# A change to a kernel

A Trainium2 kernel in Tile for eight cores. Each change is traced through the code before it is run; then its result is given, and at the end why.

## The inputs

From the reference program:

~~~python
kernel_name = 'mk_seq_postln_d1_jaxref_r8_73e5c8'
~~~

The reference program's inputs, by name, type and shape, before any split over the cores:

~~~text
L0_attn_x: bfloat16 [2, 1024, 256]
L0_attn_w_dkv: bfloat16 [256, 64]
L0_attn_w_kr: bfloat16 [256, 64]
L0_attn_w_uk: bfloat16 [64, 2048]
L0_attn_w_uv: bfloat16 [64, 2048]
L0_attn_w_dq: bfloat16 [256, 192]
L0_attn_w_qr: bfloat16 [192, 1024]
L0_attn_w_uq: bfloat16 [192, 2048]
L0_attn_w_o: bfloat16 [2048, 256]
L0_ffn_w1: bfloat16 [682, 256]
L0_ffn_w3: bfloat16 [682, 256]
L0_ffn_w2: bfloat16 [256, 682]
~~~

## The kernel

This version passes the check below.

~~~python
import numpy as np
import ml_dtypes
from contextlib import ExitStack
import concourse.bass as bass
import concourse.tile as tile
from concourse import mybir
BF = mybir.dt.bfloat16
HF = mybir.dt.float16
F32 = mybir.dt.float32
ACT = mybir.ActivationFunctionType
ALU = mybir.AluOpType
AX = mybir.AxisListType
S = 1024
D = 256
TOK = 256
HID = 682
HS = 86
SHIFT = 70.0
SCALE = float(1.0 / np.sqrt(np.float32(192.0)))
EPS = 1e-5
R_LO = float(np.exp(-80.0))
R_HI = float(np.exp(70.0))
BIAS = -SHIFT
ALL8 = ("core_a", "core_b", "hbm")
def input_shard_spec():
    return {
        "L0_attn_x": ("core_a", None, None),
        "L0_attn_w_uq": (None, ALL8),
        "L0_attn_w_uk": (None, ALL8),
        "L0_attn_w_uv": (None, ALL8),
        "L0_attn_w_o": (ALL8, None),
        "L0_ffn_w2": (ALL8, None),
    }
def _tables():
    inv = 1.0 / 10000.0 ** (np.arange(0, 64, 2, dtype=np.float32) / 64.0)
    ang = np.arange(S, dtype=np.float32)[:, None] * inv[None, :].astype(np.float32)
    cc = np.repeat(np.cos(ang).T, 2, axis=0)
    ss = np.repeat(np.sin(ang).T, 2, axis=0)
    ss[0::2] *= -1.0
    full = np.stack([np.concatenate([cc, cc]), np.concatenate([ss, ss])], axis=1)
    keys = np.concatenate([full[0:64, 0], full[0:64, 1]], axis=0)
    return np.ascontiguousarray(full).astype(np.float16), np.ascontiguousarray(keys).astype(np.float16)
def kernel(tc: tile.TileContext, ins: dict, outs: list) -> None:
    nc = tc.nc
    x = ins["L0_attn_x"]
    g = lambda n: ins["L0_attn_" + n]
    f = lambda n: ins["L0_ffn_" + n]
    out = outs[0]
    groups = [list(range(8))]
    full_np, keys_np = _tables()
    table = nc.inline_tensor(full_np, name="rope_tab")
    ktable = nc.inline_tensor(keys_np, name="rope_keys")
    eye_h = nc.inline_tensor(np.eye(128, dtype=np.float16), name="eye_h")
    eye_b = nc.inline_tensor(np.eye(128, dtype=ml_dtypes.bfloat16), name="eye_b")
    mk = np.ones((8, 128), np.float32)
    mk[7, 0:6] = 0.0
    mask_t = nc.inline_tensor(mk, name="mask_t")
    with ExitStack() as es:
        cp = es.enter_context(tc.sbuf_pool(name="const", bufs=1))
        wp = es.enter_context(tc.sbuf_pool(name="work", bufs=2))
        qp = es.enter_context(tc.sbuf_pool(name="qp", bufs=4))
        ppool = es.enter_context(tc.sbuf_pool(name="pt", bufs=5))
        psS = es.enter_context(tc.psum_pool(name="psS", bufs=2))
        psB = es.enter_context(tc.psum_pool(name="psB", bufs=1))
        xb = [cp.tile([128, 4, 256], BF, name=f"xb{i}") for i in range(2)]
        eyeb = cp.tile([128, 128], BF, name="eyeb")
        eyeh = cp.tile([128, 128], HF, name="eyeh")
        wuqs = cp.tile([96, 2, 256], BF, name="wuqs")
        wuks = cp.tile([64, 256], BF, name="wuks")
        wk = cp.tile([128, 2, 128], BF, name="wk")
        wdq = cp.tile([128, 2, 192], BF, name="wdq")
        kt = cp.tile([128, S], HF, name="kt")
        qt = cp.tile([128, 2, TOK], HF, name="qt")
        cols = ((0, 256), (256, 640), (640, 1024))
        wqr = [cp.tile([96, 2, hi - lo], BF, name=f"wqr{lo}") for lo, hi in cols]
        wqrs = [cp.tile([96, 2, hi - lo], BF, name=f"wqrs{lo}") for lo, hi in cols]
        wuvs = cp.tile([64, 256], BF, name="wuvs")
        wos = cp.tile([128, 2, 256], BF, name="wos")
        w13 = cp.tile([HS, 2, 256], BF, name="w13")
        w2s = cp.tile([32, 688], BF, name="w2s")
        xo = cp.tile([128, 2, 256], BF, name="xo")
        mask = cp.tile([128, 1], F32, name="mask")
        nc.sync.dma_start(out=xb[0][:], in_=x[0, 0:512].rearrange("(t p) d -> p t d", p=128))
        nc.scalar.dma_start(out=eyeb[:], in_=eye_b[:, :])
        nc.sync.dma_start(out=xb[1][:], in_=x[0, 512:1024].rearrange("(t p) d -> p t d", p=128))
        nc.scalar.dma_start(out=wuqs[:], in_=g("w_uq").rearrange("(r p) n -> p r n", p=96))
        nc.scalar.dma_start(out=wuks[:], in_=g("w_uk")[:, :])
        nc.sync.dma_start(out=wk[:, :, 0:64], in_=g("w_kr").rearrange("(c p) n -> p c n", p=128))
        nc.scalar.dma_start(out=wdq[:], in_=g("w_dq").rearrange("(c p) n -> p c n", p=128))
        nc.sync.dma_start(out=wk[:, :, 64:128], in_=g("w_dkv").rearrange("(c p) n -> p c n", p=128))
        nc.sync.dma_start(out=wqr[0][:], in_=g("w_qr")[:, 0:256].rearrange("(r p) n -> p r n", p=96))
        nc.sync.dma_start(out=kt[:, 0:512], in_=ktable[:, 0:512])
        nc.sync.dma_start(out=kt[:, 512:1024], in_=ktable[:, 512:1024])
        pid = nc.sync.partition_id()
        off = (pid % 4) * TOK
        nc.sync.dma_start(out=qt[:], in_=table[:, :, bass.ds(off, TOK)])
        hoff = nc.s_assert_within(pid * HS - (pid // 7) * 6, 0, HID - HS,
                                  skip_runtime_bounds_check_because="pid <= 7, and pid // 7 takes the last slice back to HID - HS")
        nc.sync.dma_start(out=wqr[1][:], in_=g("w_qr")[:, 256:640].rearrange("(r p) n -> p r n", p=96))
        nc.gpsimd.memset(w2s[:, 602:608], 0.0)
        for i, n in enumerate(("w1", "w3")):
            nc.sync.dma_start(out=w13[:, i, :], in_=f(n)[bass.ds(hoff, HS), :])
        nc.sync.dma_start(out=wqr[2][:], in_=g("w_qr")[:, 640:1024].rearrange("(r p) n -> p r n", p=96))
        nc.sync.dma_start(out=w2s[:, 0:602], in_=f("w2")[:, 0:602])
        nc.sync.dma_start(out=w2s[:, 608:688], in_=f("w2")[:, 602:682])
        nc.sync.dma_start(out=mask[:], in_=mask_t[bass.ds(pid, 1), :].rearrange("a p -> p a"))
        nc.sync.dma_start(out=wuvs[:], in_=g("w_uv")[:, :])
        nc.sync.dma_start(out=wos[:], in_=g("w_o").rearrange("(h p) n -> p h n", p=128))
        nc.sync.dma_start(out=eyeh[:], in_=eye_h[:, :])
        nc.sync.dma_start(out=xo[:], in_=x[0, bass.ds(off, TOK), :].rearrange("(t p) d -> p t d", p=128))
        mhalf = cp.tile([128, 1], F32, name="mhalf")
        nc.gpsimd.memset(mhalf[:], -0.5)
        ones = cp.tile([128, 128], F32, name="ones")
        nc.gpsimd.memset(ones[:], 1.0)
        z = cp.tile([128, 512], BF, name="z")
        nc.vector.memset(z[:], 0.0)
        warm = cp.tile([128, 1], F32, name="warm")
        nc.scalar.activation(warm[:], mhalf[:], ACT.Exp)
        es.enter_context(tc.manual_schedule(engines={mybir.EngineType.PE, mybir.EngineType.Activation, mybir.EngineType.DVE, mybir.EngineType.Pool}))
        def s_tile(dt=F32):
            return psS.tile([128, 2, 512], dt, name="ps_s")
        def bank(tag, shape, dt=F32):
            return psB.tile(shape, dt, name="ps_" + tag)
        def keep_warm(n, tag):
            zp = bank(tag, [128, 512])
            for _ in range(n):
                nc.tensor.matmul(zp[:], z[:, 0:128], z[:], start=True, stop=True)
        keep_warm(8, "C")
        pid_pe = nc.tensor.partition_id()
        off_pe = (pid_pe % 4) * TOK
        def swap(dst, src, eng):
            d = dst.rearrange("p (i two) -> p i two", two=2)
            v = src.rearrange("p (i two) -> p i two", two=2)
            for b in range(2):
                eng.tensor_copy(d[:, :, b], v[:, :, 1 - b])
        wks = cp.tile([128, 2, 128], BF, name="wks")
        for c in range(2):
            nc.gpsimd.tensor_copy(wks[:, c, 0:64], wk[:, c, 0:64])
            swap(wks[:, c, 64:128], wk[:, c, 0:64], nc.gpsimd)
        def swap_qr(i):
            for r in range(2):
                swap(wqrs[i][:, r], wqr[i][:, r], nc.gpsimd)
        swap_qr(0)
        wqk_all = cp.tile([96, 8, 256], HF, name="wqk_all")
        wvo_all = cp.tile([128, 8, 256], HF, name="wvo_all")
        wqk_own = cp.tile([96, 256], HF, name="wqk_own")
        tT = cp.tile([128, 512], BF, name="tT")
        xT = cp.tile([128, 2, S], BF, name="xT")
        def x_t(n):
            for c in range(2):
                p = s_tile(BF)[:, 0, :] if n == 0 else bank("AO"[c], [128, 512], BF)[:]
                for t in range(4):
                    nc.tensor.transpose(p[:, t * 128:(t + 1) * 128], xb[n][:, t, c * 128:(c + 1) * 128], eyeb[:])
                (nc.scalar.copy if c else nc.vector.tensor_copy)(xT[:, c, n * 512:(n + 1) * 512], p)
        x_t(0)
        p = bank("L", [128, 512], BF)
        for h in range(2):
            for r in range(2):
                nc.tensor.transpose(p[:, h * 192 + r * 96:h * 192 + r * 96 + 96], wuqs[:, r, h * 128:(h + 1) * 128], eyeb[0:96, 0:96])
        for h in range(2):
            nc.tensor.transpose(p[:, 384 + h * 64:448 + h * 64], wuks[:, h * 128:(h + 1) * 128], eyeb[0:64, 0:64])
        nc.vector.tensor_copy(tT[:], p[:])
        x_t(1)
        p = bank("L", [96, 2, 128])
        for h in range(2):
            for r in range(2):
                nc.tensor.matmul(p[:, r, h * 64:h * 64 + 64], tT[:, h * 192 + r * 96:h * 192 + r * 96 + 96],
                                 tT[:, 384 + h * 64:448 + h * 64], start=True, stop=True)
        nc.vector.tensor_copy(wqk_own[:], p[:].rearrange("p r n -> p (r n)"))
        with tc.collective(replica_groups=groups, shared_outs=[wqk_all[:]], sems=1) as cc:
            inc = cc.remote_dma_broadcast_einops(wqk_all[:], wqk_own[:], remote_sem=cc.sems[0], repeat="R p f -> S p R f")
            cc.wait_inc(cc.sems[0], inc, acquire=[wqk_all[:]])
        swap_qr(1)
        swap_qr(2)
        kn = cp.tile([128, S], HF, name="kn")
        pk = [s_tile()[:, 0, :] for _ in range(2)]
        for n in range(2):
            for c in range(2):
                nc.tensor.matmul(pk[n], wks[:, c, :], xT[:, c, n * 512:(n + 1) * 512], start=c == 0, stop=c == 1)
        ta = wp.tile([128, S], HF, name="kta")
        def rope_k(n):
            c = slice(n * 512, (n + 1) * 512)
            nc.vector.tensor_tensor(out=ta[:, c], in0=pk[n], in1=kt[:, c], op=ALU.mult)
            nc.vector.tensor_tensor(out=kn[0:64, c], in0=ta[0:64, c], in1=ta[64:128, c], op=ALU.add)
        rope_k(0)
        rope_k(1)
        cq = cp.tile([96, 2, TOK], HF, name="cq")
        pc = bank("A", [96, 2, 256])
        for m in range(2):
            for c in range(2):
                nc.tensor.matmul(pc[:, m, :], wdq[:, c, m * 96:m * 96 + 96], xT[:, c, bass.ds(off_pe, TOK)], start=c == 0, stop=c == 1)
        nc.scalar.copy(cq[:], pc[:])
        pl = [bank(t, [128, 512])[:] for t in "OC"]
        for n in range(2):
            for c in range(2):
                nc.tensor.matmul(pl[n], wk[:, c, :], xT[:, c, n * 512:(n + 1) * 512], start=c == 0, stop=c == 1)
            nc.scalar.copy(kn[64:128, n * 512:(n + 1) * 512], pl[n][64:128])
        v1 = cp.tile([128, 8, 65], HF, name="v1")
        nc.gpsimd.memset(v1[:, :, 64:65], 1.0)
        def values():
            pv = bank("C", [128, 8, 64])
            for t in range(8):
                for c in range(2):
                    nc.tensor.matmul(pv[:, t, :], xT[:, c, t * 128:(t + 1) * 128], wk[:, c, 64:128], start=c == 0, stop=c == 1)
            nc.scalar.copy(v1[:, :, 0:64], pv[:])
        qh = [cp.tile([128, 2, 2, 128], HF, name=f"qh{j}") for j in range(8)]
        def rope_q(j, tag="A"):
            part_j = 0 if j < 2 else 1 if j < 5 else 2
            lo = j * 128 - cols[part_j][0]
            ab = bank(tag, [128, 2, 256])
            for k, w in enumerate((wqr[part_j], wqrs[part_j])):
                for r in range(2):
                    nc.tensor.matmul(ab[:, k, :], w[:, r, lo:lo + 128], cq[:, r, :], start=r == 0, stop=r == 1)
            if j == 3:
                src = qp.tile([128, 2, 256], HF, name="qab")
                nc.scalar.copy(src[:], ab[:])
            else:
                src = ab
            tq = qp.tile([128, 2, 256], HF, name="qta")
            nc.vector.tensor_tensor(out=tq[:], in0=src[:], in1=qt[:], op=ALU.mult)
            for i in range(2):
                t = tq[i * 64:i * 64 + 64].rearrange("p k (b q) -> p k b q", b=2)
                (nc.vector if j < 2 else nc.gpsimd).tensor_tensor(out=qh[j][0:64, :, i, :], in0=t[:, 0], in1=t[:, 1], op=ALU.add)
        partners = {}
        def rope_mm(j, copy):
            part_j = 1 if j < 5 else 2
            lo = j * 128 - cols[part_j][0]
            a = bank("A", [128, 256])
            for r in range(2):
                nc.tensor.matmul(a[:], wqr[part_j][:, r, lo:lo + 128], cq[:, r, :], start=r == 0, stop=r == 1)
            ab = qp.tile([128, 2, 256], HF, name="qab")
            copy(ab[:, 0], a[:])
            for i in range(2):
                nc.sync.dma_start(out=ab[i::2, 1], in_=ab[1 - i::2, 0])
            partners[j] = ab
        def rope_fin(j):
            tq = qp.tile([128, 2, 256], HF, name="qta")
            nc.vector.tensor_tensor(out=tq[:], in0=partners[j][:], in1=qt[:], op=ALU.mult)
            for i in range(2):
                t = tq[i * 64:i * 64 + 64].rearrange("p k (b q) -> p k b q", b=2)
                nc.gpsimd.tensor_tensor(out=qh[j][0:64, :, i, :], in0=t[:, 0], in1=t[:, 1], op=ALU.add)
        def lat_q(j, tag="L"):
            pq = bank(tag, [128, 2, 128])
            for r in range(2):
                nc.tensor.matmul(pq[:], wqk_all[:, j, r * 128:(r + 1) * 128], cq[:, r, :], start=r == 0, stop=r == 1)
            copy = nc.scalar.copy if j < 1 else nc.vector.tensor_copy
            for i in range(2):
                copy(qh[j][64:128, :, i, :], pq[i * 64:i * 64 + 64])
        olat = [cp.tile([128, 8, 2, 64], HF, name=f"olat{b}") for b in range(2)]
        rsum = cp.tile([128, 2, 8, 2], F32, name="rsum")
        pts, pos, accs, oTs = {}, {}, {}, {}
        def chunk(i):
            return i // 16, (i // 2) % 8, i % 2
        def scores(i):
            b, j, kh = chunk(i)
            ps = psS.tile([128, 4, 256], F32, name="ps_s")
            for kb in range(4):
                kk = (kh * 4 + kb) * 128
                nc.tensor.matmul(ps[:, kb, :], kn[:, kk:kk + 128], qh[j][:, b].rearrange("p i q -> p (i q)"), start=True, stop=True)
            pt = ppool.tile([128, 4, 2, 128], BF, name="ptile")
            nc.scalar.activation(pt[:].rearrange("p k i q -> p k (i q)"), ps[:], ACT.Exp, bias=BIAS, scale=SCALE)
            pts[i] = pt
        def pv(i):
            b, j, kh = chunk(i)
            if kh == 0:
                pos[0] = bank("A" if i == 30 else "O", [128, 2, 65])
            po = pos[0]
            pt = pts.pop(i)
            for u in range(2):
                for kb in range(4):
                    nc.tensor.matmul(po[:, u, :], pt[:, kb, u, :], v1[:, kh * 4 + kb, :], start=kh == 0 and kb == 0 and u == 0, stop=kh == 1 and kb == 3 and u == 1)
            if kh == 1:
                normalize(po, b, j)
        def normalize(po, b, j):
            l = rsum[:, b, j, :]
            nc.vector.reciprocal(l, po[:, :, 64])
            nc.vector.tensor_tensor(out=olat[b][:, j], in0=po[:, :, 0:64], in1=l.unsqueeze(2).to_broadcast([128, 2, 64]), op=ALU.mult)
        def o_t(b, js, tag):
            p = bank(tag, [128, len(js), 128], HF)
            for u, j in enumerate(js):
                nc.tensor.transpose(p[:, u, :], olat[b][:, j].rearrange("p h l -> p (h l)"), eyeh[:])
            oT = wp.tile([128, len(js), 128], HF, name=f"oT{len(js)}")
            nc.vector.tensor_copy(oT[:], p[:])
            for u, j in enumerate(js):
                oTs[b, j] = oT[:, u, :]
        def proj(b, js):
            if js[0] == 0:
                accs[b] = bank("C", [128, 256])
                nc.tensor.matmul(accs[b][:], eyeb[:], xo[:, b, :], start=True, stop=False)
            for j in js:
                nc.tensor.matmul(accs[b][:], oTs.pop((b, j)), wvo_all[:, j, :], start=False, stop=j == 7)
        sc = cp.tile([128, 8], F32, name="sc")
        neg = cp.tile([128, 3], F32, name="neg")
        part = cp.tile([128, 3], F32, name="part")
        part_all = cp.tile([128, 8, 3], F32, name="part_all")
        up_own = cp.tile([128, 344], BF, name="up_own")
        up_all = cp.tile([128, 8, 344], BF, name="up_all")
        dn_own = cp.tile([128, 192], BF, name="dn_own")
        dn_all = cp.tile([128, 8, 192], BF, name="dn_all")
        nc.gpsimd.memset(dn_own[:, 160:192], 0.0)
        w13T = cp.tile([128, 4, 768], BF, name="w13T")
        nc.gpsimd.memset(w13T[:, :, 688:768], 0.0)
        wuvT = cp.tile([128, 128], BF, name="wuvT")
        wvo_own = cp.tile([128, 256], HF, name="wvo_own")
        q13 = cp.tile([HS, 2, 256], BF, name="q13")
        q2 = cp.tile([32, 688], BF, name="q2")
        def gather(dst, src):
            with tc.collective(replica_groups=groups, shared_outs=[dst[:]], sems=1) as cc:
                inc = cc.remote_dma_broadcast_einops(dst[:], src[:], remote_sem=cc.sems[0], repeat="R p f -> S p R f")
                cc.wait_inc(cc.sems[0], inc, acquire=[dst[:]])
        nc.gpsimd.memset(part[:], 0.0)
        def abs_sum(i):
            src, n = ((w13[:, 0, :], HS), (w13[:, 1, :], HS), (w2s[:], 32))[i]
            with nc.allow_low_precision(reason="fp32 sums"):
                nc.vector.tensor_reduce(part[0:n, i:i + 1], src, axis=AX.X, op=ALU.add, apply_absolute_value=True)
            if i == 2:
                nc.gpsimd.tensor_scalar(out=part[:, 0:2], in0=part[:, 0:2], scalar1=mask[:, 0:1], scalar2=None, op0=ALU.mult)
                gather(part_all, part)
        def wvo_a():
            p = bank("C", [128, 128], BF)
            for h in range(2):
                nc.tensor.transpose(p[:, h * 64:h * 64 + 64], wuvs[:, h * 128:(h + 1) * 128], eyeb[0:64, 0:64])
            nc.vector.tensor_copy(wuvT[:], p[:])
        def wvo_b():
            p = bank("C", [128, 256])
            for h in range(2):
                nc.tensor.matmul(p[h * 64:h * 64 + 64, :], wuvT[:, h * 64:h * 64 + 64], wos[:, h, :], start=True, stop=True)
            nc.vector.tensor_copy(wvo_own[:], p[:])
            gather(wvo_all, wvo_own)
        tot = cp.tile([128, 3], F32, name="tot")
        def totals():
            nc.vector.tensor_reduce(tot[:], part_all[:].rearrange("p r k -> p k r"), axis=AX.X, op=ALU.add)
        def scales():
            p3 = bank("C", [128, 3])
            nc.tensor.matmul(p3[:], ones[:], tot[:], start=True, stop=True)
            nc.vector.tensor_scalar(out=sc[:, 0:3], in0=p3[:], scalar1=1.0 / (HID * D), scalar2=None, op0=ALU.mult)
            nc.vector.tensor_scalar(out=sc[:, 3:6], in0=sc[:, 0:3], scalar1=0.5, scalar2=None, op0=ALU.mult)
            nc.vector.tensor_scalar(out=neg[:], in0=sc[:, 0:3], scalar1=-0.5, scalar2=None, op0=ALU.mult)
            nc.vector.tensor_tensor(out=sc[:, 6:7], in0=sc[:, 0:1], in1=sc[:, 1:2], op=ALU.mult)
            nc.vector.tensor_tensor(out=sc[:, 6:7], in0=sc[:, 6:7], in1=sc[:, 5:6], op=ALU.mult)
        los = [cp.tile([128, n], BF, name=f"lo{i}") for i, n in enumerate((256, 256, 688))]
        his = [cp.tile([128, n], BF, name=f"hi{i}") for i, n in enumerate((256, 256, 688))]
        q_ops = ((w13[:, 0, :], q13[:, 0, :], HS), (w13[:, 1, :], q13[:, 1, :], HS), (w2s[:], q2[:], 32))
        def quant(i, step):
            src, dst, n = q_ops[i]
            lo, hi = los[i][0:n], his[i][0:n]
            if step == 0:
                nc.vector.tensor_scalar(out=lo, in0=src, scalar1=neg[0:n, i:i + 1], scalar2=None, op0=ALU.is_lt)
            elif step == 1:
                nc.vector.tensor_scalar(out=hi, in0=src, scalar1=sc[0:n, 3 + i:4 + i], scalar2=None, op0=ALU.is_gt)
            else:
                nc.vector.tensor_tensor(out=dst, in0=hi, in1=lo, op=ALU.subtract)
        def ffn_a():
            p = bank("L", [128, 4, HS], BF)
            for i in range(2):
                for c in range(2):
                    nc.tensor.transpose(p[:, c * 2 + i, :], q13[:, i, c * 128:(c + 1) * 128], eyeb[0:HS, 0:HS])
            nc.vector.tensor_copy(up_own[:], p[:].rearrange("p a b -> p (a b)"))
            gather(up_all, up_own)
            for a in range(4):
                nc.gpsimd.tensor_copy(w13T[:, a, 0:688].rearrange("p (r h) -> p r h", r=8), up_all[:, :, a * HS:(a + 1) * HS])
        def ffn_b():
            p = bank("L", [128, 6, 32], BF)
            for k in range(6):
                m = min(128, 688 - k * 128)
                nc.tensor.transpose(p[0:m, k, :], q2[:, k * 128:k * 128 + m], eyeb[0:32, 0:32])
            nc.vector.tensor_copy(dn_own[:, 0:160], p[:, 0:5, :].rearrange("p a b -> p (a b)"))
            nc.vector.tensor_copy(dn_own[0:48, 160:192], p[0:48, 5, :])
            gather(dn_all, dn_own)
        epsb = cp.tile([128, 1], F32, name="epsb")
        nc.gpsimd.memset(epsb[:], EPS)
        def act_table(func):
            junk = wp.tile([128, 1], F32, name="junk")
            nc.scalar.activation(junk[:], ones[:, 0:1], func)
        def ln_stats(src, on_act=False):
            st = wp.tile([128, 6], F32, name="st")
            mv = wp.tile([128, 2], F32, name="mv")
            nc.vector.bn_stats(st[:], src)
            nc.vector.bn_aggr(mv[:], st[:])
            rs = wp.tile([128, 1], F32, name="rs")
            if on_act:
                sd = wp.tile([128, 1], F32, name="sd")
                nc.scalar.activation(sd[:], mv[:, 1:2], ACT.Sqrt, bias=epsb[:])
                nc.vector.reciprocal(rs[:], sd[:])
                return mv, rs
            ve = wp.tile([128, 1], F32, name="ve")
            nc.vector.tensor_scalar(out=ve[:], in0=mv[:, 1:2], scalar1=EPS, scalar2=None, op0=ALU.add)
            nc.gpsimd.tensor_tensor(out=rs[:], in0=ve[:], in1=mhalf[:, 0:1], op=ALU.pow)
            return mv, rs
        def ln_apply(dst, src, mv, rs):
            nc.vector.tensor_scalar(out=dst, in0=src, scalar1=mv[:, 0:1], scalar2=rs[:], op0=ALU.subtract, op1=ALU.mult)
        every = [cp.tile([128, 8, 256], BF, name=f"every{b}") for b in range(2)]
        y = [cp.tile([128, 256], BF, name=f"y{b}") for b in range(2)]
        flag = cp.tile([128, 1], F32, name="flag")
        flag_all = cp.tile([128, 8, 1], F32, name="flag_all")
        st8 = {}
        def t_stats(b, on_act=False):
            st8[b, "ln"] = ln_stats(accs[b][:], on_act)
        def t_apply(b):
            x1h = wp.tile([128, 256], HF, name="x1h")
            ln_apply(x1h[:], accs[b][:], *st8[b, "ln"])
            st8[b, "x1h"] = x1h
        def t_tr(b):
            x1T = wp.tile([128, 2, 128], HF, name="x1T")
            p = bank("L", [128, 2, 128], HF)
            for c in range(2):
                nc.tensor.transpose(p[:, c, :], st8[b, "x1h"][:, c * 128:(c + 1) * 128], eyeh[:])
            nc.vector.tensor_copy(x1T[:], p[:])
            st8[b, "x1T"] = x1T
            st8[b, "gT"] = wp.tile([128, 6, 128], BF, name="gT")
        def t_up(b, n, wide, tag="A"):
            x1T = st8[b, "x1T"]
            p = s_tile()[:, :, 0:256] if wide else bank(tag, [128, 2, 256])[:]
            for kk in range(2):
                k = n * 2 + kk
                for i in range(2):
                    for c in range(2):
                        nc.tensor.matmul(p[:, i, kk * 128:(kk + 1) * 128], w13T[:, c * 2 + i, k * 128:(k + 1) * 128], x1T[:, c, :], start=c == 0, stop=c == 1)
            th = qp.tile([128, 256], F32, name="th")
            st8[b, n] = p, th
            nc.scalar.activation(th[:], p[:, 0, :], ACT.Tanh, scale=sc[:, 3:4])
        def t_gate(b, n):
            (p, th), gT = st8[b, n], st8[b, "gT"]
            nc.vector.scalar_tensor_tensor(out=th[:], in0=th[:], scalar=1.0, in1=p[:, 0, :], op0=ALU.add, op1=ALU.mult)
            nc.vector.scalar_tensor_tensor(out=gT[:, 2 * n:2 * n + 2, :].rearrange("p k t -> p (k t)"), in0=th[:], scalar=sc[:, 6:7], in1=p[:, 1, :], op0=ALU.mult, op1=ALU.mult)
        def t_down(b, on_act=False, order=range(6)):
            gT = st8[b, "gT"]
            p = bank("L", [128, 256])
            nc.tensor.matmul(p[:], eyeh[:], st8[b, "x1h"][:], start=True, stop=False)
            for k in order:
                nc.tensor.matmul(p[:], gT[:, k, :], dn_all[:, :, k * 32:(k + 1) * 32], start=False, stop=k == order[-1])
            st8[b, "p2"], st8[b, "ln2"] = p, ln_stats(p[:], on_act)
        def t_out(b):
            ln_apply(y[b][:], st8[b, "p2"][:], *st8[b, "ln2"])
        def flags():
            ok = wp.tile([128, 16, 2], F32, name="ok")
            l = rsum[:].rearrange("p b j i -> p (b j i)")
            o = ok[:].rearrange("p a b -> p (a b)")
            nc.vector.tensor_scalar(out=o, in0=l, scalar1=R_LO, scalar2=None, op0=ALU.is_ge)
            nc.vector.scalar_tensor_tensor(out=o, in0=l, scalar=R_HI, in1=o, op0=ALU.is_le, op1=ALU.mult)
            with nc.allow_low_precision(reason="0 or 1"):
                nc.vector.tensor_reduce(flag[:], o, axis=AX.X, op=ALU.min)
        def send(b, parts=1):
            rows = out[:, :, :].flatten_outer_dims().rearrange("(r b p) n -> b p r n", r=8, b=2)[b]
            n = 128 // parts
            cuts = [slice(i * n, (i + 1) * n) for i in range(parts)]
            with tc.collective(replica_groups=groups, shared_outs=[every[b][:]], sems=parts) as cc:
                incs = [cc.remote_dma_broadcast_einops(every[b][c], y[b][c], remote_sem=m, repeat="R p f -> S p R f") for c, m in zip(cuts, cc.sems)]
                for c, m, inc in zip(cuts, cc.sems, incs):
                    cc.wait_inc(m, inc, acquire=[every[b][c]])
            for c in cuts:
                nc.sync.dma_start(out=rows[c], in_=every[b][c])
        rope_q(0)
        lat_q(0)
        rope_q(1, "O")
        values()
        scores(0)
        lat_q(1)
        abs_sum(0)
        scores(1)
        rope_q(2)
        abs_sum(1)
        fill = {
            0: [(lat_q, 2), (rope_q, 3)], 1: [(lat_q, 3), (rope_mm, 4, nc.scalar.copy)], 2: [(rope_mm, 5, nc.vector.tensor_copy), (abs_sum, 2), (wvo_a,)],
            3: [(lat_q, 4), (rope_fin, 4)], 4: [(rope_mm, 6, nc.scalar.copy), (wvo_b,)], 5: [(lat_q, 5), (rope_fin, 5)],
            6: [(rope_mm, 7, nc.vector.tensor_copy), (totals,)], 7: [(lat_q, 6), (rope_fin, 6)], 8: [(scales,)], 9: [(lat_q, 7), (rope_fin, 7), (quant, 0, 0)],
            10: [(o_t, 0, (0, 1), "A"), (quant, 0, 1), (quant, 0, 2)], 11: [(proj, 0, (0, 1)), (quant, 1, 0), (quant, 1, 1)],
            12: [(o_t, 0, (2, 3), "A"), (quant, 1, 2)], 13: [(proj, 0, (2, 3)), (ffn_a,), (quant, 2, 0)], 14: [(o_t, 0, (4, 5), "A"), (quant, 2, 1)],
            15: [(proj, 0, (4, 5)), (quant, 2, 2)], 16: [(ffn_b,)],
            17: [(o_t, 0, (6, 7), "A")], 18: [(proj, 0, (6, 7)), (t_stats, 0)], 19: [(t_apply, 0)], 20: [(o_t, 1, (0, 1), "A")],
            22: [(t_tr, 0), (proj, 1, (0, 1))], 23: [(t_up, 0, 0, False, "A")],
            24: [(t_up, 0, 1, False, "L"), (t_gate, 0, 0)], 25: [(t_up, 0, 2, False, "A"), (t_gate, 0, 1)], 26: [(o_t, 1, (2, 3), "L"), (t_gate, 0, 2)],
            27: [(t_down, 0), (proj, 1, (2, 3))], 28: [(o_t, 1, (4, 5), "A")], 29: [(proj, 1, (4, 5)), (t_out, 0), (send, 0)],
        }
        for i in range(32):
            if i + 2 < 32:
                scores(i + 2)
            late = i != 31 and (i % 2 or i == 30)
            if late:
                pv(i)
            for fn, *a in fill.get(i, ()):
                fn(*a)
            if not late:
                pv(i)
        act_table(ACT.Sqrt)
        o_t(1, (6, 7), "L")
        proj(1, (6, 7))
        keep_warm(7, "O")
        t_stats(1, True)
        act_table(ACT.Tanh)
        t_apply(1)
        t_tr(1)
        flags()
        gather(flag_all, flag)
        x1T, gT = st8[1, "x1T"], st8[1, "gT"]
        hs, ths, h3s = [], [], {}
        for n in range(3):
            hs.append([s_tile()[:, 0, 0:256] if n < 2 else bank("A", [128, 256])[:], bank("OCL"[n], [128, 256])[:]])
        for n, i in ((0, 0), (1, 0), (0, 1), (2, 0), (2, 1), (1, 1)):
            h = hs[n][i]
            for kk in range(2):
                k = n * 2 + kk
                for c in range(2):
                    nc.tensor.matmul(h[:, kk * 128:(kk + 1) * 128], w13T[:, c * 2 + i, k * 128:(k + 1) * 128], x1T[:, c, :], start=c == 0, stop=c == 1)
        for n in range(3):
            h = hs[n]
            th = qp.tile([128, 256], BF, name="thb")
            nc.scalar.activation(th[:], h[0], ACT.Tanh, scale=sc[:, 3:4])
            ths.append(th)
        def gate_a(n):
            nc.vector.scalar_tensor_tensor(out=ths[n][:], in0=ths[n][:], scalar=1.0, in1=hs[n][0], op0=ALU.add, op1=ALU.mult)
        def gate_b(n):
            o = gT[:, 2 * n:2 * n + 2, :].rearrange("p k t -> p (k t)")
            if n in h3s:
                nc.vector.tensor_tensor(out=o, in0=ths[n][:], in1=h3s[n][:], op=ALU.mult)
            else:
                nc.vector.scalar_tensor_tensor(out=o, in0=ths[n][:], scalar=sc[:, 6:7], in1=hs[n][1], op0=ALU.mult, op1=ALU.mult)
        gate_a(0)
        gate_a(1)
        for n in (2, 1):
            h3s[n] = qp.tile([128, 256], BF, name="h3s")
            nc.scalar.activation(h3s[n][:], hs[n][1], ACT.Copy, scale=sc[:, 6:7])
        act_table(ACT.Sqrt)
        gate_b(0)
        gate_a(2)
        gate_b(2)
        gate_b(1)
        good = wp.tile([128, 1], F32, name="good")
        nc.vector.tensor_reduce(good[:], flag_all[:, :, 0], axis=AX.X, op=ALU.min)
        t_down(1, True, (0, 1, 4, 5, 2, 3))
        pg = bank("C", [1, 1])
        nc.tensor.matmul(pg[:], good[:], ones[:, 0:1], start=True, stop=True)
        t_out(1)
        ngood = cp.tile([1, 1], mybir.dt.int32, name="ngood")
        nc.vector.tensor_copy(ngood[:], pg[:])
        send(1, 2)
        count = nc.values_load(ngood[0:1, 0:1], min_val=0, max_val=128)
        with tc.If(count < 128):
            for b in range(2):
                for j in range(8):
                    po = bank("O", [128, 2, 65])
                    for i in range(2):
                        ps = s_tile()
                        for n in range(2):
                            nc.tensor.matmul(ps[:, n, :], qh[j][:, b, i, :], kn[:, n * 512:(n + 1) * 512], start=True, stop=True)
                        mx = wp.tile([128, 1], F32, name="mx")
                        nc.vector.tensor_reduce(mx[:], ps[:].rearrange("p n k -> p (n k)"), axis=AX.X, op=ALU.max)
                        nm = wp.tile([128, 1], F32, name="nm")
                        nc.vector.tensor_scalar(out=nm[:], in0=mx[:], scalar1=-SCALE, scalar2=None, op0=ALU.mult)
                        pe = wp.tile([128, 8, 128], BF, name="pe")
                        nc.scalar.activation(pe[:].rearrange("p k q -> p (k q)"), ps[:].rearrange("p n k -> p (n k)"), ACT.Exp, bias=nm[:], scale=SCALE)
                        pp = bank("A", [128, 8, 128], BF)
                        for kb in range(8):
                            nc.tensor.transpose(pp[:, kb, :], pe[:, kb, :], eyeb[:])
                        pt = wp.tile([128, 8, 128], BF, name="pt2")
                        nc.vector.tensor_copy(pt[:], pp[:])
                        for kb in range(8):
                            nc.tensor.matmul(po[:, i, :], pt[:, kb, :], v1[:, kb, :], start=kb == 0, stop=kb == 7)
                    normalize(po, b, j)
                for m in range(4):
                    o_t(b, (2 * m, 2 * m + 1), "L")
                    proj(b, (2 * m, 2 * m + 1))
                t_stats(b)
                t_apply(b)
                t_tr(b)
                for n in range(3):
                    t_up(b, n, False)
                    t_gate(b, n)
                t_down(b)
                t_out(b)
                send(b)
~~~

## The check

Each version is built for the chip and then run in the instruction-level simulator with its race detector on. The run must end, and the outputs must be finite and agree with the reference within bounds. A version can fail by a data race, a semaphore race, a deadlock, NaN or inf, wrong values, a read of memory that it has not written, or a refusal by the build. The simulator fills memory that was never written with NaN and refuses most reads of bytes that still belong to an earlier tile. Tile gives a tile its slot at its first write; tiles of one tag take their slots in the order in which the code first writes them, while other ready work may be reordered; a deadlock over slots is found when the kernel is built. The race detector takes semaphore waits and drains, with what follows from them, as order. Queue order serves between TensorE's matmuls and transposes, except in the row-tile case below; on another engine it does not order a compute instruction's write after an earlier compute instruction's read, whatever the distance. It also counts as data races, when nothing orders them, two engines on one PSUM bank and 32-partition quadrant, reads included; two matmuls from different row tiles of one tiling mode into one bank and quadrant; and two Pool instructions in which different Q7 cores both read or both write the same 16 partitions, the cores being counted from each operand's start partition. A wait on an engine's compute instruction covers its earlier compute instructions. Most reads of SBUF or PSUM bytes last written under another tensor's name are refused, padding included.

## Change 1, to the kernel above

~~~diff
--- before.py
+++ after.py
@@ -238,7 +238,7 @@
             nc.vector.tensor_tensor(out=tq[:], in0=partners[j][:], in1=qt[:], op=ALU.mult)
             for i in range(2):
                 t = tq[i * 64:i * 64 + 64].rearrange("p k (b q) -> p k b q", b=2)
-                nc.gpsimd.tensor_tensor(out=qh[j][0:64, :, i, :], in0=t[:, 0], in1=t[:, 1], op=ALU.add)
+                (nc.vector if j in (4, 5, 6) else nc.gpsimd).tensor_tensor(out=qh[j][0:64, :, i, :], in0=t[:, 0], in1=t[:, 1], op=ALU.add)
         def lat_q(j, tag="L"):
             pq = bank(tag, [128, 2, 128])
             for r in range(2):
@@ -461,13 +461,13 @@
         rope_q(2)
         abs_sum(1)
         fill = {
-            0: [(lat_q, 2), (rope_q, 3)], 1: [(lat_q, 3), (rope_mm, 4, nc.scalar.copy)], 2: [(rope_mm, 5, nc.vector.tensor_copy), (abs_sum, 2), (wvo_a,)],
+            0: [(lat_q, 2), (rope_q, 3)], 1: [(lat_q, 3), (rope_mm, 4, nc.scalar.copy)], 2: [(rope_mm, 5, nc.vector.tensor_copy), (wvo_a,)],
             3: [(lat_q, 4), (rope_fin, 4)], 4: [(rope_mm, 6, nc.scalar.copy), (wvo_b,)], 5: [(lat_q, 5), (rope_fin, 5)],
-            6: [(rope_mm, 7, nc.vector.tensor_copy), (totals,)], 7: [(lat_q, 6), (rope_fin, 6)], 8: [(scales,)], 9: [(lat_q, 7), (rope_fin, 7), (quant, 0, 0)],
-            10: [(o_t, 0, (0, 1), "A"), (quant, 0, 1), (quant, 0, 2)], 11: [(proj, 0, (0, 1)), (quant, 1, 0), (quant, 1, 1)],
-            12: [(o_t, 0, (2, 3), "A"), (quant, 1, 2)], 13: [(proj, 0, (2, 3)), (ffn_a,), (quant, 2, 0)], 14: [(o_t, 0, (4, 5), "A"), (quant, 2, 1)],
-            15: [(proj, 0, (4, 5)), (quant, 2, 2)], 16: [(ffn_b,)],
-            17: [(o_t, 0, (6, 7), "A")], 18: [(proj, 0, (6, 7)), (t_stats, 0)], 19: [(t_apply, 0)], 20: [(o_t, 1, (0, 1), "A")],
+            6: [(rope_mm, 7, nc.vector.tensor_copy)], 7: [(lat_q, 6), (rope_fin, 6)], 8: [(abs_sum, 2)], 9: [(rope_fin, 7), (lat_q, 7)],
+            10: [(o_t, 0, (0, 1), "A")], 11: [(proj, 0, (0, 1)), (totals,)], 12: [(o_t, 0, (2, 3), "A"), (scales,)],
+            13: [(proj, 0, (2, 3)), (quant, 0, 0), (quant, 0, 1)], 14: [(o_t, 0, (4, 5), "A"), (quant, 0, 2), (quant, 1, 0)],
+            15: [(proj, 0, (4, 5)), (quant, 1, 1), (quant, 1, 2)], 16: [(ffn_a,), (quant, 2, 0)],
+            17: [(o_t, 0, (6, 7), "A"), (quant, 2, 1)], 18: [(proj, 0, (6, 7)), (t_stats, 0), (quant, 2, 2)], 19: [(t_apply, 0), (ffn_b,)], 20: [(o_t, 1, (0, 1), "A")],
             22: [(t_tr, 0), (proj, 1, (0, 1))], 23: [(t_up, 0, 0, False, "A")],
             24: [(t_up, 0, 1, False, "L"), (t_gate, 0, 0)], 25: [(t_up, 0, 2, False, "A"), (t_gate, 0, 1)], 26: [(o_t, 1, (2, 3), "L"), (t_gate, 0, 2)],
             27: [(t_down, 0), (proj, 1, (2, 3))], 28: [(o_t, 1, (4, 5), "A")], 29: [(proj, 1, (4, 5)), (t_out, 0), (send, 0)],
~~~

### Trace

1. The diff, hunk by hunk.
   - Hunk 1: the two adds in `rope_fin` move from Pool to VectorE for j = 4, 5, 6. They touch `tq` (tag `qta`, 4 slots) and `qh[j][0:64]`. j = 7 stays on Pool.
   - Hunk 2, trip 2: `(abs_sum, 2)` leaves. It touches `w2s`, `part`, `mask`, `part_all` and the gather's semaphore.
   - Trip 6: `totals` leaves. Trip 8: `scales` is replaced by `(abs_sum, 2)`. Trip 9: `rope_fin` now precedes `lat_q`, and `quant` leaves.
   - Trips 11 and 12: `totals` follows `proj(0, (0, 1))`, and `scales` follows `o_t(0, (2, 3))`. `scales` uses PSUM tag `ps_C`.
   - Trips 13 to 18: the nine `quant` steps move here. `ffn_a` goes to trip 16 and `ffn_b` to trip 19, both on tag `ps_L`.

2. Hunk 1: is the add legal on VectorE? `t = tq[i * 64:i * 64 + 64]` gives both inputs one start partition, 0 for i = 0 and 64 for i = 1. The inputs therefore share a start quadrant, so the hang described by the Trainium skill's VectorE page (two SBUF inputs in different quadrants) does not arise. The output starts at partition 0 and is fp16 in SBUF. The operands are four-dimensional views cut down to `[64, 2, 128]` on each side: `t[:, 0]` is (k=0, b, q) with 2 x 128, and `qh[j][0:64, :, i, :]` is 2 x 128. `rope_q` for j < 2 already has this form on VectorE.

3. Hunk 1: is the read after the write ordered? `tq` is written by a VectorE multiply and read by a VectorE add. These are tracked tile accesses, and Tile derives the read-after-write dependency with its semaphore. The later reader of `qh[j]`, `scores`, has its dependency tracked likewise. For j = 4, `rope_fin` runs in trip 3, while `scores(8)` runs at the head of trip 6. For j = 7, `rope_fin` runs in trip 9 and `scores(14)` in trip 12. Each write precedes its reader.

4. Trip 9's swap: `rope_fin(7)` writes `qh[7][0:64]`, and `lat_q(7)` writes `qh[7][64:128]`. The halves are disjoint and neither reads the other. `partners[7]` was made in trip 6. The order is immaterial.

5. Is `part` complete when gathered? `abs_sum(0)` and `abs_sum(1)` run before the loop and write columns 0 and 1. `abs_sum(2)` at trip 8 writes column 2, masks columns 0 and 1 on Pool, and gathers. `part_all` is then read by `totals` at trip 11, after `cc.wait_inc(cc.sems[0], inc, acquire=[dst[:]])` in the gather. `tot` is written at 11 and read at 12. `neg` and `sc` are written at 12 and read at 13 by `quant(0, 0)` and `quant(0, 1)`. No read precedes its write in code order.

6. The quant chain: (0,0), (0,1) at 13; (0,2), (1,0) at 14; (1,1), (1,2) at 15; `ffn_a` at 16 reads `q13`, both halves already written. (2,0) is at 16, (2,1) at 17, (2,2) at 18, and `ffn_b` at 19 reads `q2`. `t_up(0, 0)` at 23 reads `w13T`, and `t_down(0)` at 27 reads `dn_all`. The data order holds in the text.

7. Tag `ps_L` in the new places: `lat_q(7)` at 9, `ffn_a` at 16, `ffn_b` at 19, `t_tr(0)` at 22, `t_up(0, 1)` at 24. Each of the first four is evacuated by a copy inside its own function, before the next tile of the tag. The bank passes on without overlap.

8. Tag `ps_C` in the new places. `psB` has `bufs=1`, and `bank` names the tile `"ps_" + tag`, so every "C" tile shares one slot. Order of first writes in the old text, up to trip 22: `keep_warm`, `pl[1]`, `values`, `wvo_a` (trip 2), `wvo_b` (trip 4), `scales` (trip 8), `accs[0]` (trip 11), `accs[1]` (trip 22). In the new text, `scales` comes at 12, after `accs[0]` at 11. Is `accs[0]` finished by trip 12?

9. `proj(0, (0, 1))` at 11 runs `accs[b] = bank("C", [128, 256])` and writes it with `start=True, stop=False`. Later accesses follow: matmuls for j = 2, 3 at 13, for 4, 5 at 15, for 6, 7 at 18 (with `stop=j == 7`), then `bn_stats` in `t_stats` at 18 and `ln_apply` at 19. The tile is released only after all of its accessors, hence not before trip 19's `t_apply(0)`.

10. At 12, `scales` runs `p3 = bank("C", [128, 3])` and then `nc.tensor.matmul(p3[:], ones[:], tot[:], start=True, stop=True)`. This is p3's first write, and the only `ps_C` slot is held by `accs[0]`. The matmul must therefore wait for the VectorE `ln_apply` of trip 19, which needs the TensorE matmuls of trips 13, 15 and 18.

11. Could those later matmuls go ahead of p3's matmul? `tc.manual_schedule(engines={mybir.EngineType.PE, ... DVE, ...})` was entered before the loop and includes PE and DVE, so TensorE's instructions keep the order written. The matmul of trip 12 stands ahead of `proj(0, (2, 3))` at 13. The cycle is: p3's matmul waits for `accs[0]`'s release; the release waits for the trip 13 matmuls; those stand behind p3's matmul on TensorE. On VectorE likewise, the `sc` writes of `scales` and the `quant` steps stand ahead of `t_stats(0)`. The only other banks are tags A, O, L and the two `psS` slots of two banks each, eight in all, so there is no second slot for "C".

12. Could the clash show otherwise, as a clobbered accumulator? A silent overwrite would need p3 to take the slot while `accs[0]` is live. Slots are granted only from the free pool, so wrong values or a bank race are not reached; the build's slot allocation stalls first.

13. Weighing: hunk 1, the gather order, the quant order and tag `ps_L` close. The one fault is the one-slot tag `ps_C`, requested by `scales` in trip 12 between two matmul groups of the still-open `accs[0]`. It holds on every schedule that keeps TensorE's written order. The forecast is a deadlock over slots, found when the kernel is built.

Verdict before the run: it deadlocks (chance of passing: 3 in 100).

### Result

The version deadlocked.

~~~text
concourse.bass_interp.DeadlockException: Deadlock detected!
Tile ps_C_713 (needed by I-714, InstMatmult from kernel.py::335) is waiting for a slot of tag 'ps_C' (without tag= or offset=, a tile's tag is its name) of pool 'psB' (bufs=1); all of that tag's slots are held by ps_C_696.
If the tiles on a line above must be live at the same time, raise bufs= for their tag or give some of them another tag.
Core 0, ins I-715, InstTensorScalarPtr from kernel.py::336 deadlocked waiting for instruction I-714, InstMatmult from kernel.py::335 to complete in instruction I-715
Core 0, ins I-716, InstTensorScalarPtr from kernel.py::337 deadlocked waiting for instruction I-715, InstTensorScalarPtr from kernel.py::336 to complete in instruction I-716
Core 0, ins I-717, InstTensorScalarPtr from kernel.py::338 deadlocked waiting for instruction I-715, InstTensorScalarPtr from kernel.py::336 to complete in instruction I-717
Core 0, ins I-717, InstTensorScalarPtr from kernel.py::338 deadlocked waiting for instruction I-716, InstTensorScalarPtr from kernel.py::337 to start in instruction I-717
Core 0, ins I-718, InstTensorTensor from kernel.py::339 deadlocked waiting for instruction I-715, InstTensorScalarPtr from kernel.py::336 to complete in instruction I-718
Core 0, ins I-718, InstTensorTensor from kernel.py::339 deadlocked waiting for instruction I-717, InstTensorScalarPtr from kernel.py::338 to start in instruction I-718
Core 0, ins I-719, InstTensorTensor from kernel.py::340 deadlocked waiting for instruction I-718, InstTensorTensor from kernel.py::339 to complete in instruction I-719
Core 0, ins I-719, InstTensorTensor from kernel.py::340 deadlocked waiting for instruction I-716, InstTensorScalarPtr from kernel.py::337 to complete in instruction I-719
Core 0, ins I-721, InstMatmult from kernel.py::271 deadlocked waiting for instruction I-714, InstMatmult from kernel.py::335 to start in instruction I-721
Core 0, ins I-722, InstMatmult from kernels/tile_own_ad
~~~

## Trying a fix

Steps 8 to 11 found this fault: `ps_C_713`, needed by I-714, is `p3` of `scales`, and its holder `ps_C_696` is `accs[0]`. The message is cut after I-722. `p3` needs a bank idle in trip 12; "L" is idle between `lat_q(7)` and `ffn_a`.

~~~diff
--- before.py
+++ after.py
@@ -332,5 +332,5 @@
             nc.vector.tensor_reduce(tot[:], part_all[:].rearrange("p r k -> p k r"), axis=AX.X, op=ALU.add)
         def scales():
-            p3 = bank("C", [128, 3])
+            p3 = bank("L", [128, 3])
             nc.tensor.matmul(p3[:], ones[:], tot[:], start=True, stop=True)
             nc.vector.tensor_scalar(out=sc[:, 0:3], in0=p3[:], scalar1=1.0 / (HID * D), scalar2=None, op0=ALU.mult)
~~~

The tag `ps_L` was last taken by `lat_q(7)` in trip 9, whose copies precede `scales` in the text, and is next taken by `ffn_a` in trip 16, after the one read of `p3`. Nothing open holds it, so the slot cycle is gone and `accs[0]` keeps "C". No bank is added. The remaining risk is a second fault in the moved gathers or quant steps, hidden so far because the build stopped; their written order looks sound. Chance of passing: 90 in 100.

The patched version passed the check.

The run confirms that the check passes once `p3` has tag "L", with the rest of change 1 in place; the patched version was not run on a chip. The patch cures the fault and gives up no part of the change. The moved gathers, `quant` steps and VectorE adds passed only together. By the code, tag "O" is another place: `pv(11)` has finished with it, and `pv(12)` comes after the fill of trip 12.

## Why change 1 failed

The deciding rule is Tile's release rule: a slot is freed only after all accessors of its tile, and with one slot a newcomer waits for that. Under `tc.manual_schedule` the accessors that `accs[0]` still lacks cannot pass the waiting matmul. Before the change the same `p3` line was protected because `scales` ran in trip 8, before the first write of `accs[0]` in trip 11.

On a chip. The build stops while the instructions are being ordered, so no program exists and nothing reaches a chip.

The trace in hindsight. The forecast was right, and by the real cause: steps 8 to 11 decided it, above all step 10's "This is p3's first write, and the only `ps_C` slot is held by `accs[0]`". One detail of step 11 is false: `(quant, 2, 2)` follows `(t_stats, 0)` in trip 18, so only eight of the nine `quant` steps stand ahead of `t_stats(0)`; the cycle does not need the ninth. The patched version keeps the VectorE adds and the moved `quant` and `ffn` steps, so its pass bears out, for the check and for all of them together, that steps 2 to 7 were right to find no fault there. Step 7's list of "L" tiles left room for `p3` between trips 9 and 16.

To carry over. When a call that takes a single-slot PSUM tag is moved to a later trip under a manual schedule, list which tile holds that tag there and when its last reader runs; a tile still open there, such as an accumulator, deadlocks with the newcomer if any of its remaining accesses is queued behind the newcomer's first write or behind an instruction that waits for that write.
